# A change to a kernel

A Trainium2 kernel in Tile for eight cores. Each change is traced through the code before it is run; then its result is given, and at the end why.

## The inputs

From the reference program:

~~~python
kernel_name = 'mk_seq_preln_d1_jaxref_r4_332231'
_drawn_inputs = setup_float32
def setup_float32(seed: int=0):
    np.random.seed(seed)
    _w = jnp.asarray
    def _L0_attn_setup():
        import jax, jax.numpy as jnp
        import numpy as np
        B, S, QD = (2, 1024, 512)
        H, D = (32, 64)
        INNER = H * D
        key = jax.random.key(0)
        ks = jax.random.split(key, 6)
        scale = 1.0 / np.sqrt(QD)
        return {'hidden_states': jax.random.normal(ks[0], (B, S, QD), dtype=jnp.float32), 'Wq': jax.random.normal(ks[1], (QD, INNER), dtype=jnp.float32) * scale, 'Wk': jax.random.normal(ks[2], (QD, INNER), dtype=jnp.float32) * scale, 'Wv': jax.random.normal(ks[3], (QD, INNER), dtype=jnp.float32) * scale, 'Wo': jax.random.normal(ks[4], (INNER, QD), dtype=jnp.float32) * (1.0 / np.sqrt(INNER)), 'bo': jax.random.normal(ks[5], (QD,), dtype=jnp.float32) * 0.01}
    _L0_attn_in = _L0_attn_setup()
    def _L0_ffn_setup():
        import jax, jax.numpy as jnp
        import numpy as np
        E, TOP_K, D, H = (8, 2, 512, 352)
        B, S = (2, 512)
        key = jax.random.key(0)
        ks = jax.random.split(key, 8)
        x = jax.random.normal(ks[0], (B, S, D), dtype=jnp.float32)
        gate_w = jax.random.normal(ks[1], (E, D), dtype=jnp.float32) * (1.0 / np.sqrt(D))
        gate_b = jax.random.normal(ks[2], (E,), dtype=jnp.float32) * 0.01
        bias = jnp.zeros((E,), dtype=jnp.float32)
        w1 = jax.random.normal(ks[3], (E, H, D), dtype=jnp.float32) * (1.0 / np.sqrt(D))
        b1 = jax.random.normal(ks[4], (E, H), dtype=jnp.float32) * 0.01
        w2 = jax.random.normal(ks[5], (E, D, H), dtype=jnp.float32) * (1.0 / np.sqrt(H))
        b2 = jax.random.normal(ks[6], (E, D), dtype=jnp.float32) * 0.01
        return {'x': x, 'gate_w': gate_w, 'gate_b': gate_b, 'bias': bias, 'w1': w1, 'b1': b1, 'w2': w2, 'b2': b2}
    _L0_ffn_in = _L0_ffn_setup()
    _d = {'L0_attn_hidden_states': _L0_attn_in['hidden_states'], 'L0_attn_Wq': _L0_attn_in['Wq'], 'L0_attn_Wk': _L0_attn_in['Wk'], 'L0_attn_Wv': _L0_attn_in['Wv'], 'L0_attn_Wo': _L0_attn_in['Wo'], 'L0_attn_bo': _L0_attn_in['bo'], 'L0_ffn_gate_w': _L0_ffn_in['gate_w'], 'L0_ffn_gate_b': _L0_ffn_in['gate_b'], 'L0_ffn_bias': _L0_ffn_in['bias'], 'L0_ffn_w1': _L0_ffn_in['w1'], 'L0_ffn_b1': _L0_ffn_in['b1'], 'L0_ffn_w2': _L0_ffn_in['w2'], 'L0_ffn_b2': _L0_ffn_in['b2']}
    _x0 = _d['L0_attn_hidden_states']
    _d['L0_attn_hidden_states'] = jax.random.normal(jax.random.fold_in(jax.random.key(0), 1), (1, 2048, 512), dtype=_x0.dtype)
    del _x0
    return _d
def setup_float32(seed=0):
    import zlib
    import numpy as np
    out = dict(_drawn_inputs(seed))
    spreads = {'L0_ffn_bias': (0.0, 0.1)}
    factors = {'L0_ffn_b1': 8.0, 'L0_ffn_b2': 8.0}
    for name, (base, spread) in spreads.items():
        noise = np.random.default_rng([zlib.crc32(name.encode()), seed]).standard_normal(out[name].shape)
        drawn = base * np.exp(spread * noise) if base else spread * noise
        out[name] = jnp.asarray(drawn.astype(out[name].dtype))
    for name, factor in factors.items():
        out[name] = (out[name] * factor).astype(out[name].dtype)
    return out
def setup_inputs():
    return {k: jnp.asarray(v).astype(jnp.bfloat16) for k, v in setup_float32(0).items()}
~~~

## The kernel

This version passes the check below.

~~~python
from contextlib import ExitStack
from concourse import bass, mybir
F32 = mybir.dt.float32
BF16 = mybir.dt.bfloat16
U32 = mybir.dt.uint32
ALU = mybir.AluOpType
ACT = mybir.ActivationFunctionType
ENG = mybir.EngineType
CORES = ("core_a", "core_b", "hbm")
G = 2816
NT = 22
def input_shard_spec():
    return {
        "L0_attn_hidden_states": (None, CORES, None),
        "L0_ffn_w1": (None, None, CORES),
        "L0_ffn_w2": (None, CORES, None),
    }
def kernel(tc, ins, outs):
    nc = tc.nc
    x_d = ins["L0_attn_hidden_states"]
    out_d = outs[0]
    def after(later, earlier, why):
        tc.add_manual_dep(later.ins, earlier.ins.name,
                          mybir.DependencyInfo(mybir.DependencyClass.Sync, mybir.DependencyReason.DATA), reason=why)
    with ExitStack() as ctx:
        const = ctx.enter_context(tc.tile_pool(name="const", bufs=1))
        big = ctx.enter_context(tc.tile_pool(name="big", bufs=1))
        work = ctx.enter_context(tc.tile_pool(name="work", bufs=2))
        PS = bass.MemoryType.PSUM
        mm = ctx.enter_context(tc.tile_pool(name="mm", bufs=2, space=PS))
        nmp = ctx.enter_context(tc.tile_pool(name="nmp", bufs=2, space=PS))
        tpp = ctx.enter_context(tc.tile_pool(name="tpp", bufs=2, space=PS))
        ph1 = tc.alloc_tile_pool(name="ph1", bufs=1)
        kvr = big.tile([128, 1040], BF16, name="kvr")
        kvg = big.tile([128, 16, 65], BF16, name="kvg")
        w1a = big.tile([128, 4, G], BF16, name="w1a")
        w2a = big.tile([128, 8, NT, 64], BF16, name="w2a")
        og0 = big.tile([128, 8, 512], BF16, name="og0")
        PIECES = ((0, 4), (4, 6), (6, 8))
        og1 = [big.tile([128, 8, 64 * (b - a)], BF16, name=f"og1{a}") for a, b in PIECES]
        nc.scalar.preload_act_table_set("silu_and_others")
        xs = [const.tile([128, 512], BF16, name=f"xs{t}") for t in range(2)]
        for t in range(2):
            nc.sync.dma_start(out=xs[t][:], in_=x_d[0, t * 128:(t + 1) * 128, :])
        w = {}
        def load_w(nm, key, c, pool):
            tl = pool.tile([128, 4, 512], BF16, name=f"{nm}{c}")
            w[nm, c] = tl
            return nc.sync.dma_start(
                out=tl[:], in_=ins[key][:, c * 512:(c + 1) * 512].rearrange("(k p) n -> p k n", p=128))
        w1s = big.tile([128, NT, 64], BF16, name="w1s")
        w2s = big.tile([64, 8, 352], BF16, name="w2s")
        load_w("wk", "L0_attn_Wk", 0, ph1)
        load_w("wv", "L0_attn_Wv", 0, ph1)
        nc.sync.dma_start(out=w2s[:], in_=ins["L0_ffn_w2"].rearrange("e d h -> d e h"))
        last = None
        gw = const.tile([8, 512], BF16, name="gw")
        b1r = const.tile([NT, 128], BF16, name="b1r")
        b2s = const.tile([8, 512], BF16, name="b2s")
        bob = const.tile([128, 512], BF16, name="bob")
        gb2 = const.tile([128, 2, 8], BF16, name="gb2")
        for c in range(1, 4):
            load_w("wk", "L0_attn_Wk", c, ph1)
            if c == 2:
                nc.sync.dma_start(
                    out=w1s[:],
                    in_=ins["L0_ffn_w1"].rearrange("e h d -> (e h) d").rearrange("(t p) d -> p t d", p=128))
            load_w("wv", "L0_attn_Wv", c, ph1)
            if c == 3:
                nc.sync.dma_start(out=gw[:], in_=ins["L0_ffn_gate_w"][:, :])
                nc.sync.dma_start(out=b1r[:], in_=ins["L0_ffn_b1"][:, :].flatten().rearrange("(t p) -> t p", p=128))
                nc.sync.dma_start(out=bob[:], in_=ins["L0_attn_bo"][None, :].to_broadcast([128, 512]))
                nc.sync.dma_start(out=b2s[:], in_=ins["L0_ffn_b2"][:, :])
                nc.sync.dma_start(out=gb2[:, 0, :], in_=ins["L0_ffn_gate_b"][None, :].to_broadcast([128, 8]))
                nc.sync.dma_start(out=gb2[:, 1, :], in_=ins["L0_ffn_bias"][None, :].to_broadcast([128, 8]))
        for c in range(4):
            last = load_w("wq", "L0_attn_Wq", c, big)
        ident = const.tile([128, 128], BF16, name="ident")
        nc.gpsimd.memset(ident[:], 1.0)
        nc.gpsimd.affine_select(out=ident[:], in_=ident[:], pattern=[[1, 128]], base=0, channel_multiplier=-1,
                                compare_op=ALU.is_equal, fill=0.0)
        neghalf = const.tile([128, 1], F32, name="neghalf")
        nc.gpsimd.memset(neghalf[:], -0.5)
        half = const.tile([128, 1], F32, name="half")
        nc.gpsimd.memset(half[:], 0.5)
        warm = const.tile([128, 512], BF16, name="warm")
        nc.vector.memset(warm[:], 0.0)
        def ln_stats(src):
            st = work.tile([128, 6], F32, name="st")
            mv = work.tile([128, 2], F32, name="mv")
            rs = work.tile([128, 2], F32, name="rs")
            nc.vector.bn_stats(out=st[:], in_=src)
            nc.vector.bn_aggr(out=mv[:], in_=st[:])
            nc.vector.tensor_scalar_add(rs[:, 1:2], mv[:, 1:2], 1e-5)
            nc.gpsimd.tensor_tensor(rs[:, 0:1], rs[:, 1:2], neghalf[:], ALU.pow)
            return mv, rs
        xnT = big.tile([128, 4, 256], BF16, name="xnT")
        xn = []
        rs1 = [const.tile([128, 1], F32, name=f"rs1{t}") for t in range(2)]
        clamp = [const.tile([128, 1], F32, name=f"clamp{t}") for t in range(2)]
        for t in range(2):
            st = work.tile([128, 6], F32, name="st")
            mv = work.tile([128, 2], F32, name="mv")
            nc.vector.bn_stats(out=st[:], in_=xs[t][:])
            nc.vector.bn_aggr(out=mv[:], in_=st[:])
            xn.append(work.tile([128, 512], BF16, name="xn"))
            nc.vector.tensor_scalar_sub(xn[t][:], xs[t][:], mv[:, 0:1])
            v = work.tile([128, 1], F32, name="v")
            nc.vector.tensor_scalar_add(v[:], mv[:, 1:2], 1e-5)
            nc.gpsimd.tensor_tensor(rs1[t][:], v[:], neghalf[:], ALU.pow)
            nc.gpsimd.tensor_tensor(clamp[t][:], v[:], half[:], ALU.pow)
            nc.gpsimd.tensor_scalar_mul(clamp[t][:], clamp[t][:], 1e-6)
        K = [ph1.tile([128, 2048], BF16, name=f"K{t}") for t in range(2)]
        V = [ph1.tile([128, 16, 130], BF16, name=f"V{t}") for t in range(2)]
        for t in range(2):
            nc.gpsimd.memset(V[t][:].rearrange("p a (h e) -> p (a h) e", h=2)[:, :, 64:65], 1.0)
        sched = tc.manual_schedule(engines={ENG.PE})
        ctx.enter_context(sched)
        cc = ctx.enter_context(tc.collective(
            replica_groups=[list(range(8))],
            shared_outs=[kvr[:], kvg[:], w1a[:], w2a[:], og0[:], *[o[:] for o in og1]], sems=8))
        s_a2a, s_ag, s_w1, s_w2, s_o0, *s_o1 = cc.sems
        ps = mm.tile([128, 512], F32, name="ps")
        for i in range(8):
            nc.tensor.matmul(ps[:], lhsT=warm[:, 0:128], rhs=warm[:], start=True, stop=True)
        for t in range(2):
            tp = tpp.tile([128, 4, 128], BF16, name="tp")
            for k in range(4):
                nc.tensor.transpose(tp[:, k, :], xn[t][:, k * 128:(k + 1) * 128], ident[:])
            nc.scalar.copy(out=xnT[:, :, t * 128:(t + 1) * 128], in_=tp[:])
        pay = big.tile([128, 16, 65], BF16, name="pay")
        def proj_k(c):
            for t in range(2):
                ps = mm.tile([128, 512], F32, name="ps")
                for k in range(4):
                    nc.tensor.matmul(ps[:], lhsT=xnT[:, k, t * 128:(t + 1) * 128], rhs=w["wk", c][:, k, :],
                                     start=k == 0, stop=k == 3)
                nc.scalar.activation(out=K[t][:, c * 512:(c + 1) * 512], in_=ps[:], func=ACT.Relu,
                                     scale=rs1[t][:, 0:1])
        def proj_v(c):
            for t in range(2):
                ps = mm.tile([128, 512], F32, name="ps")
                for k in range(4):
                    nc.tensor.matmul(ps[:], lhsT=xnT[:, k, t * 128:(t + 1) * 128], rhs=w["wv", c][:, k, :],
                                     start=k == 0, stop=k == 3)
                nc.vector.tensor_scalar_mul(
                    V[t][:].rearrange("p a (h e) -> p (a h) e", h=2)[:, 8 * c:8 * c + 8, 0:64],
                    ps[:].rearrange("p (a e) -> p a e", a=8), rs1[t][:, 0:1])
        def kvpairs(c):
            ps = nmp.tile([128, 2, 512], F32, name="nm")
            for i in range(4):
                p = 4 * c + i
                for t in range(2):
                    for h in range(2):
                        nc.tensor.matmul(ps[64 * h:64 * h + 64, 0, 65 * i:65 * i + 65],
                                         lhsT=K[t][:, p * 128 + 64 * h:p * 128 + 64 * h + 64],
                                         rhs=V[t][:, p, 65 * h:65 * h + 65], start=t == 0, stop=t == 1,
                                         tile_position=(0, 64 * h))
            nc.vector.tensor_copy(out=pay[:, 4 * c:4 * c + 4, :],
                                  in_=ps[:, 0, 0:260].rearrange("p (a e) -> p a e", a=4))
        w2t = big.tile([128, NT, 64], BF16, name="w2t")
        w2sf = w2s[:].rearrange("p e h -> p (e h)")
        w1t = big.tile([64, G], BF16, name="w1t")
        def w2_tr(b):
            tp = tpp.tile([128, 11, 64], BF16, name="tp")
            for t in range(11):
                g = b * 11 + t
                nc.tensor.transpose(tp[:, t, :], w2sf[:, g * 128:(g + 1) * 128], ident[0:64, 0:64])
            nc.scalar.copy(out=w2t[:, b * 11:b * 11 + 11, :], in_=tp[:])
        def w1_tr(b):
            lo, hi = b * 8, min(NT, b * 8 + 8)
            tp = tpp.tile([128, 8, 128], BF16, name="tp")
            for t in range(lo, hi):
                nc.tensor.transpose(tp[0:64, t - lo, :], w1s[:, t, :], ident[:])
            nc.scalar.copy(out=w1t[:, lo * 128:hi * 128], in_=tp[0:64, 0:hi - lo, :].rearrange("p a b -> p (a b)"))
        proj_k(0)
        proj_v(0)
        proj_k(1)
        w2_tr(0)
        proj_v(1)
        kvpairs(0)
        w2_tr(1)
        proj_k(2)
        proj_v(2)
        kvpairs(1)
        proj_k(3)
        w1_tr(0)
        proj_v(3)
        w1_tr(1)
        kvpairs(2)
        w1_tr(2)
        n1 = 0
        def send_w1(k, dep):
            n = cc.remote_dma_broadcast_einops(w1a[:, k, :], w1t[16 * k:16 * k + 16, :], remote_sem=s_w1,
                                               repeat="R p c -> S (R p) c")
            after(cc.last_trigger, dep, "behind the loads")
            return n
        n1 += send_w1(0, last)
        selsum = const.tile([128, 16], BF16, name="selsum")
        sel32 = const.tile([128, 16], F32, name="sel32")
        nc.vector.reduce_sum(out=sel32[:], in_=ident[:].rearrange("a (r p) -> a p r", p=16), axis=mybir.AxisListType.X)
        nc.vector.tensor_copy(out=selsum[:], in_=sel32[:])
        selE = const.tile([8, 8, 128], BF16, name="selE")
        nc.gpsimd.memset(selE[:], 1.0)
        nc.gpsimd.affine_select(out=selE[:], in_=selE[:], pattern=[[1, 8], [0, 128]], base=0, channel_multiplier=-1,
                                compare_op=ALU.is_equal, fill=0.0)
        iota8 = const.tile([128, 8], F32, name="iota8")
        nc.gpsimd.iota(iota8[:], pattern=[[1, 8]], base=0, channel_multiplier=0, allow_small_or_imprecise_dtypes=True)
        xb = [const.tile([128, 512], F32, name=f"xb{t}") for t in range(2)]
        for t in range(2):
            nc.gpsimd.tensor_add(xb[t][:], xs[t][:], bob[:])
        gb = const.tile([128, 8], F32, name="gb")
        nc.gpsimd.tensor_add(gb[:], gb2[:, 0, :], gb2[:, 1, :])
        gwp = const.tile([8, 4, 8, 16], BF16, name="gwp")
        nc.gpsimd.tensor_copy(out=gwp[:], in_=gw[:].rearrange("e (r k q) -> e k r q", r=8, k=4))
        gwT = const.tile([128, 4, 8], BF16, name="gwT")
        b1T = const.tile([128, NT], F32, name="b1T")
        tp = tpp.tile([128, 4 * 8 + NT], BF16, name="tp")
        for k in range(4):
            nc.tensor.transpose(tp[:, 8 * k:8 * k + 8], gwp[:, k, :, :].rearrange("e r q -> e (r q)"), ident[0:8, 0:8])
        nc.tensor.transpose(tp[:, 32:32 + NT], b1r[:], ident[0:NT, 0:NT])
        nc.vector.tensor_copy(out=gwT[:].rearrange("p a b -> p (a b)"), in_=tp[:, 0:32])
        nc.vector.tensor_copy(out=b1T[:], in_=tp[:, 32:32 + NT])
        qT = big.tile([128, 16, 256], BF16, name="qT")
        def qproj(j):
            ps = mm.tile([128, 2, 256], F32, name="ps")
            for i in range(2):
                p = 2 * j + i
                for k in range(4):
                    nc.tensor.matmul(ps[:, i, :], lhsT=w["wq", p // 4][:, k, (p % 4) * 128:(p % 4 + 1) * 128],
                                     rhs=xnT[:, k, :], start=k == 0, stop=k == 3)
            nc.scalar.activation(out=qT[:, 2 * j:2 * j + 2, :], in_=ps[:], func=ACT.Relu)
        qproj(0)
        kvpairs(3)
        ph1.release()
        ph2 = ctx.enter_context(tc.tile_pool(name="ph2", bufs=1, reuse_waits="tile"))
        n = cc.remote_dma_broadcast_einops(kvr[:], pay[:].rearrange("p a e -> p (a e)"), remote_sem=s_a2a,
                                           rearrange="R (S p) c -> S (R p) c")
        x1 = cc.last_trigger
        cc.wait_inc(s_a2a, n, acquire=[kvr[:]])
        wo = []
        for c in range(4):
            wo.append(big.tile([128, 4, 512], BF16, name=f"wo{c}"))
        def load_wo(c, dep):
            d = nc.sync.dma_start(
                out=wo[c][:],
                in_=ins["L0_attn_Wo"][c * 512:(c + 1) * 512, :].rearrange("(k p) n -> p k n", p=128))
            after(d, dep, "behind the exchange")
            return d
        load_wo(0, x1)
        for j in range(1, 4):
            qproj(j)
        kv16 = big.tile([16, 1040], BF16, name="kv16")
        ps = nmp.tile([128, 2, 512], F32, name="nm")
        ps2 = mm.tile([128, 512], F32, name="ps")
        for i, (lo, n) in enumerate(((0, 512), (512, 512), (1024, 16))):
            o = ps[0:16, i, 0:n] if i < 2 else ps2[0:16, 0:n]
            nc.tensor.matmul(o, lhsT=selsum[:], rhs=kvr[:, lo:lo + n], start=True, stop=True)
        nc.vector.tensor_copy(out=kv16[:, 0:1024], in_=ps[0:16, :, :].rearrange("p a b -> p (a b)"))
        nc.vector.tensor_copy(out=kv16[:, 1024:1040], in_=ps2[0:16, 0:16])
        n = cc.remote_dma_broadcast_einops(kvg[:].rearrange("p a e -> p (a e)"), kv16[:], remote_sem=s_ag,
                                           repeat="R p c -> S (R p) c")
        x2t = cc.last_trigger
        cc.wait_inc(s_ag, n, acquire=[kvg[:]])
        for c in range(1, 4):
            d = load_wo(c, x2t)
        for k in range(1, 4):
            n1 += send_w1(k, d)
        cc.wait_inc(s_w1, n1, acquire=[w1a[:]])
        n2 = cc.remote_dma_broadcast_einops(
            w2a[:].rearrange("p r a b -> p r (a b)"), w2t[:].rearrange("p a b -> p (a b)"), remote_sem=s_w2,
            repeat="R p c -> S p R c")
        cc.wait_inc(s_w2, n2, acquire=[w2a[:]])
        qproj(4)
        qproj(5)
        aT = [ph2.tile([128, 16, 128], BF16, name=f"aT{t}") for t in range(2)]
        aN = [ph2.tile([128, 16, 2, 64], BF16, name=f"aN{t}") for t in range(2)]
        def attn(t, p0, n):
            ps = nmp.tile([128, 2, 512], F32, name="nm")
            for i in range(n):
                for h in range(2):
                    nc.tensor.matmul(ps[:, h, 65 * i:65 * i + 65],
                                     lhsT=qT[64 * h:64 * h + 64, p0 + i, t * 128:(t + 1) * 128],
                                     rhs=kvg[64 * h:64 * h + 64, p0 + i, :], start=True, stop=True,
                                     tile_position=(64 * h, 0))
            pv = ps[:, :, 0:65 * n].rearrange("p h (a e) -> p h a e", e=65)
            rc = work.tile([128, 2, 6], F32, name="rc")
            nc.vector.tensor_scalar_max(rc[:, :, 0:n], pv[:, :, :, 64], clamp[t][:, 0:1])
            nc.vector.reciprocal(rc[:, :, 0:n], rc[:, :, 0:n])
            nc.vector.tensor_mul(aN[t][:, p0:p0 + n, :, :].rearrange("p a h e -> p h a e"), pv[:, :, :, 0:64],
                                 rc[:, :, 0:n].unsqueeze(3).to_broadcast([128, 2, n, 64]))
        def attn_tr(t, b):
            tp = tpp.tile([128, 8, 128], BF16, name="tp")
            for i in range(8):
                nc.tensor.transpose(tp[:, i, :], aN[t][:, b * 8 + i, :, :].rearrange("p h e -> p (h e)"), ident[:])
            nc.scalar.copy(out=aT[t][:, b * 8:b * 8 + 8, :], in_=tp[:])
        x2 = [ph2.tile([128, 512], F32, name=f"x2{t}") for t in range(2)]
        xT = [ph2.tile([128, 4, 128], BF16, name=f"xT{t}") for t in range(2)]
        xTl = [ph2.tile([128, 4, 128], BF16, name=f"xTl{t}") for t in range(2)]
        cT = [ph2.tile([8, 128], BF16, name=f"cT{t}") for t in range(2)]
        cb = [ph2.tile([128, 8, 128], BF16, name=f"cb{t}") for t in range(2)]
        hs = [ph2.tile([128, NT, 128], BF16, name=f"hs{t}") for t in range(2)]
        hw = [ph2.tile([128, NT, 128], BF16, name=f"hw{t}") for t in range(2)]
        acc = {}
        def wo_mm(t, lo, hi):
            if lo == 0:
                acc[t] = mm.tile([128, 512], F32, name="ps")
            for p in range(lo, hi):
                nc.tensor.matmul(acc[t][:], lhsT=aT[t][:, p, :], rhs=wo[p // 4][:, p % 4, :],
                                 start=p == 0, stop=p == 15)
        hilo = {}
        def ln2(t):
            nc.vector.tensor_add(x2[t][:], acc[t][:], xb[t][:])
            mv, rs = ln_stats(x2[t][:])
            hi = work.tile([128, 4, 8, 16], BF16, name="hi")
            lo = work.tile([128, 4, 8, 16], BF16, name="lo")
            perm = "p (r k q) -> p k r q"
            nc.vector.tensor_scalar(out=hi[:], in0=x2[t][:].rearrange(perm, r=8, k=4), scalar1=mv[:, 0:1],
                                    scalar2=rs[:, 0:1], op0=ALU.subtract, op1=ALU.mult)
            x32 = work.tile([128, 512], F32, name="x32")
            nc.gpsimd.tensor_scalar(out=x32[:], in0=x2[t][:], scalar1=mv[:, 0:1], scalar2=rs[:, 0:1],
                                    op0=ALU.subtract, op1=ALU.mult)
            nc.gpsimd.tensor_sub(lo[:], x32[:].rearrange(perm, r=8, k=4), hi[:])
            hilo[t] = hi, lo
        def ln2_tr(t, which):
            src, dst = hilo[t][which], (xT, xTl)[which][t]
            tp = tpp.tile([128, 4, 128], BF16, name="tp")
            for k in range(4):
                nc.tensor.transpose(tp[:, k, :], src[:, k, :, :].rearrange("p r q -> p (r q)"), ident[:])
            nc.scalar.copy(out=dst[:], in_=tp[:])
        cbl = {}
        def score(t):
            sps = tpp.tile([128, 8], F32, name="tp")
            n = 0
            for src in (xT[t], xTl[t]):
                for k in range(4):
                    nc.tensor.matmul(sps[:], lhsT=src[:, k, :], rhs=gwT[:, k, :], start=n == 0, stop=n == 7)
                    n += 1
            sc = work.tile([128, 8], F32, name="sc")
            nc.vector.tensor_add(sc[:], sps[:], gb[:])
            m8 = work.tile([128, 8], F32, name="m8")
            ix = work.tile([128, 8], U32, name="ix")
            ixf = work.tile([128, 2], F32, name="ixf")
            nc.vector.max(out=m8[:], in_=sc[:])
            df = work.tile([128, 1], F32, name="df")
            nc.vector.tensor_sub(df[:], m8[:, 0:1], m8[:, 1:2])
            nc.vector.max_index(out=ix[:], in_max=m8[:], in_values=sc[:])
            nc.vector.tensor_copy(out=ixf[:], in_=ix[:, 0:2])
            th = work.tile([128, 1], F32, name="th")
            nc.scalar.activation(out=th[:], in_=df[:], func=ACT.Tanh, scale=0.5)
            pp = work.tile([128, 2], F32, name="pp")
            nc.vector.tensor_scalar(out=pp[:, 0:1], in0=th[:], scalar1=0.5, scalar2=0.5, op0=ALU.mult, op1=ALU.add)
            nc.vector.tensor_scalar(out=pp[:, 1:2], in0=th[:], scalar1=-0.5, scalar2=0.5, op0=ALU.mult, op1=ALU.add)
            c1 = work.tile([128, 8], F32, name="c1")
            c2 = work.tile([128, 8], F32, name="c2")
            cbl[t] = work.tile([128, 8], BF16, name="cb16")
            nc.vector.tensor_scalar(out=c1[:], in0=iota8[:], scalar1=ixf[:, 0:1], scalar2=pp[:, 0:1],
                                    op0=ALU.is_equal, op1=ALU.mult)
            nc.vector.tensor_scalar(out=c2[:], in0=iota8[:], scalar1=ixf[:, 1:2], scalar2=pp[:, 1:2],
                                    op0=ALU.is_equal, op1=ALU.mult)
            nc.vector.tensor_add(cbl[t][:], c1[:], c2[:])
        def comb_t(t):
            tp = tpp.tile([8, 128], BF16, name="tp")
            nc.tensor.transpose(tp[:], cbl[t][:], ident[:])
            nc.vector.tensor_copy(out=cT[t][:], in_=tp[:])
        def comb_b(t):
            ps = nmp.tile([128, 8, 128], F32, name="nm")
            for e in range(8):
                nc.tensor.matmul(ps[:, e, :], lhsT=selE[:, e, :], rhs=cT[t][:], start=True, stop=True)
            nc.scalar.copy(out=cb[t][:], in_=ps[:])
        def s1(t, b):
            lo, hi = 4 * b, min(NT, 4 * b + 4)
            ps = mm.tile([128, 4, 128], F32, name="ps")
            for tt in range(lo, hi):
                for k in range(4):
                    nc.tensor.matmul(ps[:, tt - lo, :], lhsT=w1a[:, k, tt * 128:(tt + 1) * 128], rhs=xT[t][:, k, :],
                                     start=k == 0, stop=k == 3)
            for tt in range(lo, hi):
                nc.scalar.activation(out=hs[t][:, tt, :], in_=ps[:, tt - lo, :], func=ACT.Silu, bias=b1T[:, tt:tt + 1])
        def weigh(t):
            for tt in range(NT):
                e0, e1 = (tt * 128) // 352, (tt * 128 + 127) // 352
                nc.vector.tensor_mul(hw[t][:, tt, :], hs[t][:, tt, :], cb[t][:, e1, :])
                if e0 != e1:
                    a = e1 * 352 - tt * 128
                    nc.vector.tensor_mul(hw[t][0:a, tt, :], hs[t][0:a, tt, :], cb[t][0:a, e0, :])
        def s2(t, r0, r1):
            n = r1 - r0
            ps = nmp.tile([128, 2, 512], F32, name="nm")
            o = ps[:, 0, 0:64 * n]
            nc.tensor.matmul(o, lhsT=cT[t][:], rhs=b2s[:, 64 * r0:64 * r1], start=True, stop=False)
            for tt in range(NT):
                nc.tensor.matmul(o.rearrange("p (r d) -> p r d", r=n), lhsT=hw[t][:, tt, :],
                                 rhs=w2a[:, r0:r1, tt, :], start=False, stop=tt == NT - 1)
            ob = work.tile([128, 512], BF16, name="ob")
            nc.vector.tensor_add(ob[:, 0:64 * n], o, x2[t][:, 64 * r0:64 * r1])
            return ob
        def emit(t, ob, c0, c1, og, s):
            n = cc.remote_dma_broadcast_einops(og[:], ob[:, 0:c1 - c0], remote_sem=s, repeat="R p c -> S p R c")
            cc.wait_inc(s, n, acquire=[og[:]])
            nc.sync.dma_start(out=out_d[0, :, c0:c1].rearrange("(r t p) d -> t p r d", r=8, t=2)[t], in_=og[:])
        attn(0, 0, 6)
        attn(0, 6, 6)
        qproj(6)
        qproj(7)
        attn(0, 12, 4)
        attn_tr(0, 0)
        attn(1, 0, 6)
        attn_tr(0, 1)
        wo_mm(0, 0, 8)
        attn(1, 6, 6)
        wo_mm(0, 8, 12)
        attn(1, 12, 4)
        attn_tr(1, 0)
        wo_mm(0, 12, 16)
        attn_tr(1, 1)
        ln2(0)
        wo_mm(1, 0, 16)
        ln2(1)
        ln2_tr(0, 0)
        s1(0, 0)
        s1(0, 1)
        ln2_tr(0, 1)
        s1(0, 2)
        score(0)
        s1(0, 3)
        ln2_tr(1, 0)
        s1(0, 4)
        comb_t(0)
        s1(0, 5)
        comb_b(0)
        weigh(0)
        s1(1, 0)
        ln2_tr(1, 1)
        s1(1, 1)
        score(1)
        ob = s2(0, 0, 8)
        emit(0, ob, 0, 512, og0, s_o0)
        comb_t(1)
        s1(1, 2)
        comb_b(1)
        s1(1, 3)
        s1(1, 4)
        s1(1, 5)
        weigh(1)
        for (r0, r1), og, sem in zip(PIECES, og1, s_o1):
            emit(1, s2(1, r0, r1), 64 * r0, 64 * r1, og, sem)
~~~

## The check

Each version is built for the chip and then run in the instruction-level simulator with its race detector on. The run must end, and the outputs must be finite and agree with the reference within bounds. A version can fail by a data race, a semaphore race, a deadlock, NaN or inf, wrong values, a read of memory that it has not written, or a refusal by the build. The simulator fills memory that was never written with NaN and refuses most reads of bytes that still belong to an earlier tile. Tile gives a tile its slot at its first write; tiles of one tag take their slots in the order in which the code first writes them, while other ready work may be reordered; a deadlock over slots is found when the kernel is built.

## Change 1, to the kernel above

~~~diff
--- before.py
+++ after.py
@@ -48,29 +48,35 @@
             w[nm, c] = tl
             return nc.sync.dma_start(
                 out=tl[:], in_=ins[key][:, c * 512:(c + 1) * 512].rearrange("(k p) n -> p k n", p=128))
-        w1s = big.tile([128, NT, 64], BF16, name="w1s")
-        w2s = big.tile([64, 8, 352], BF16, name="w2s")
+        w1s = big.tile([128, 11, 2, 64], BF16, name="w1s")
+        w2s = big.tile([128, 4, 352], BF16, name="w2s")
         load_w("wk", "L0_attn_Wk", 0, ph1)
         load_w("wv", "L0_attn_Wv", 0, ph1)
-        nc.sync.dma_start(out=w2s[:], in_=ins["L0_ffn_w2"].rearrange("e d h -> d e h"))
+        for a in range(2):
+            nc.sync.dma_start(out=w2s[64 * a:64 * a + 64, :, :],
+                              in_=ins["L0_ffn_w2"][4 * a:4 * a + 4].rearrange("e d h -> d e h"))
         last = None
         gw = const.tile([8, 512], BF16, name="gw")
-        b1r = const.tile([NT, 128], BF16, name="b1r")
-        b2s = const.tile([8, 512], BF16, name="b2s")
+        b1r = const.tile([128, 128], BF16, name="b1r")
+        b2s = const.tile([128, 512], BF16, name="b2s")
+        nc.vector.memset(b1r[:], 0.0)
+        nc.vector.memset(b2s[:], 0.0)
         bob = const.tile([128, 512], BF16, name="bob")
         gb2 = const.tile([128, 2, 8], BF16, name="gb2")
         for c in range(1, 4):
             load_w("wk", "L0_attn_Wk", c, ph1)
             if c == 2:
-                nc.sync.dma_start(
-                    out=w1s[:],
-                    in_=ins["L0_ffn_w1"].rearrange("e h d -> (e h) d").rearrange("(t p) d -> p t d", p=128))
+                for a in range(2):
+                    nc.sync.dma_start(
+                        out=w1s[:, :, a, :],
+                        in_=ins["L0_ffn_w1"][4 * a:4 * a + 4].rearrange("e h d -> (e h) d").rearrange(
+                            "(j p) d -> p j d", p=128))
             load_w("wv", "L0_attn_Wv", c, ph1)
             if c == 3:
                 nc.sync.dma_start(out=gw[:], in_=ins["L0_ffn_gate_w"][:, :])
-                nc.sync.dma_start(out=b1r[:], in_=ins["L0_ffn_b1"][:, :].flatten().rearrange("(t p) -> t p", p=128))
+                nc.sync.dma_start(out=b1r[0:NT, :], in_=ins["L0_ffn_b1"][:, :].flatten().rearrange("(t p) -> t p", p=128))
                 nc.sync.dma_start(out=bob[:], in_=ins["L0_attn_bo"][None, :].to_broadcast([128, 512]))
-                nc.sync.dma_start(out=b2s[:], in_=ins["L0_ffn_b2"][:, :])
+                nc.sync.dma_start(out=b2s[0:8, :], in_=ins["L0_ffn_b2"][:, :])
                 nc.sync.dma_start(out=gb2[:, 0, :], in_=ins["L0_ffn_gate_b"][None, :].to_broadcast([128, 8]))
                 nc.sync.dma_start(out=gb2[:, 1, :], in_=ins["L0_ffn_bias"][None, :].to_broadcast([128, 8]))
         for c in range(4):
@@ -146,61 +152,62 @@
                 nc.vector.tensor_scalar_mul(
                     V[t][:].rearrange("p a (h e) -> p (a h) e", h=2)[:, 8 * c:8 * c + 8, 0:64],
                     ps[:].rearrange("p (a e) -> p a e", a=8), rs1[t][:, 0:1])
-        def kvpairs(c):
+        def kvpairs(g):
             ps = nmp.tile([128, 2, 512], F32, name="nm")
-            for i in range(4):
-                p = 4 * c + i
-                for t in range(2):
-                    for h in range(2):
-                        nc.tensor.matmul(ps[64 * h:64 * h + 64, 0, 65 * i:65 * i + 65],
-                                         lhsT=K[t][:, p * 128 + 64 * h:p * 128 + 64 * h + 64],
-                                         rhs=V[t][:, p, 65 * h:65 * h + 65], start=t == 0, stop=t == 1,
-                                         tile_position=(0, 64 * h))
-            nc.vector.tensor_copy(out=pay[:, 4 * c:4 * c + 4, :],
-                                  in_=ps[:, 0, 0:260].rearrange("p (a e) -> p a e", a=4))
+            for c in range(2):
+                for i in range(4):
+                    p = 8 * g + 4 * c + i
+                    for t in range(2):
+                        for h in range(2):
+                            nc.tensor.matmul(ps[64 * h:64 * h + 64, c, 65 * i:65 * i + 65],
+                                             lhsT=K[t][:, p * 128 + 64 * h:p * 128 + 64 * h + 64],
+                                             rhs=V[t][:, p, 65 * h:65 * h + 65], start=t == 0, stop=t == 1,
+                                             tile_position=(0, 64 * h))
+            nc.vector.tensor_copy(out=pay[:, 8 * g:8 * g + 8, :].rearrange("p (c a) e -> p c (a e)", c=2),
+                                  in_=ps[:, :, 0:260])
         w2t = big.tile([128, NT, 64], BF16, name="w2t")
         w2sf = w2s[:].rearrange("p e h -> p (e h)")
-        w1t = big.tile([64, G], BF16, name="w1t")
+        w1t = big.tile([128, 11, 128], BF16, name="w1t")
+        HALVES = ((0, 6), (6, 11))
         def w2_tr(b):
-            tp = tpp.tile([128, 11, 64], BF16, name="tp")
-            for t in range(11):
-                g = b * 11 + t
-                nc.tensor.transpose(tp[:, t, :], w2sf[:, g * 128:(g + 1) * 128], ident[0:64, 0:64])
-            nc.scalar.copy(out=w2t[:, b * 11:b * 11 + 11, :], in_=tp[:])
+            lo, hi = HALVES[b]
+            tp = tpp.tile([128, 6, 128], BF16, name="tp")
+            for j in range(lo, hi):
+                nc.tensor.transpose(tp[:, j - lo, :], w2sf[:, j * 128:(j + 1) * 128], ident[:])
+            nc.scalar.copy(out=w2t[:].rearrange("p (a j) d -> p j a d", a=2)[:, lo:hi, :, :],
+                           in_=tp[:, 0:hi - lo, :].rearrange("p j (a d) -> p j a d", a=2))
         def w1_tr(b):
-            lo, hi = b * 8, min(NT, b * 8 + 8)
-            tp = tpp.tile([128, 8, 128], BF16, name="tp")
-            for t in range(lo, hi):
-                nc.tensor.transpose(tp[0:64, t - lo, :], w1s[:, t, :], ident[:])
-            nc.scalar.copy(out=w1t[:, lo * 128:hi * 128], in_=tp[0:64, 0:hi - lo, :].rearrange("p a b -> p (a b)"))
+            lo, hi = HALVES[b]
+            tp = tpp.tile([128, 6, 128], BF16, name="tp")
+            for j in range(lo, hi):
+                nc.tensor.transpose(tp[:, j - lo, :], w1s[:, j, :, :].rearrange("p a d -> p (a d)"), ident[:])
+            nc.vector.tensor_copy(out=w1t[:, lo:hi, :], in_=tp[:, 0:hi - lo, :])
         proj_k(0)
         proj_v(0)
         proj_k(1)
+        proj_v(1)
         w2_tr(0)
-        proj_v(1)
+        proj_k(2)
         kvpairs(0)
+        proj_v(2)
         w2_tr(1)
-        proj_k(2)
-        proj_v(2)
-        kvpairs(1)
         proj_k(3)
-        w1_tr(0)
         proj_v(3)
-        w1_tr(1)
-        kvpairs(2)
-        w1_tr(2)
         n1 = 0
-        def send_w1(k, dep):
-            n = cc.remote_dma_broadcast_einops(w1a[:, k, :], w1t[16 * k:16 * k + 16, :], remote_sem=s_w1,
-                                               repeat="R p c -> S (R p) c")
-            after(cc.last_trigger, dep, "behind the loads")
+        def send_w1(kk, dep=None):
+            a, k = divmod(kk, 4)
+            n = cc.remote_dma_broadcast_einops(
+                w1a[:, k, a * 1408:a * 1408 + 1408],
+                w1t[16 * kk:16 * kk + 16, :, :].rearrange("p j c -> p (j c)"), remote_sem=s_w1,
+                repeat="R p c -> S (R p) c")
+            if dep is not None:
+                after(cc.last_trigger, dep, "behind the loads")
             return n
-        n1 += send_w1(0, last)
         selsum = const.tile([128, 16], BF16, name="selsum")
         sel32 = const.tile([128, 16], F32, name="sel32")
         nc.vector.reduce_sum(out=sel32[:], in_=ident[:].rearrange("a (r p) -> a p r", p=16), axis=mybir.AxisListType.X)
         nc.vector.tensor_copy(out=selsum[:], in_=sel32[:])
-        selE = const.tile([8, 8, 128], BF16, name="selE")
+        selE = const.tile([128, 8, 128], BF16, name="selE")
         nc.gpsimd.memset(selE[:], 1.0)
         nc.gpsimd.affine_select(out=selE[:], in_=selE[:], pattern=[[1, 8], [0, 128]], base=0, channel_multiplier=-1,
                                 compare_op=ALU.is_equal, fill=0.0)
@@ -211,16 +218,23 @@
             nc.gpsimd.tensor_add(xb[t][:], xs[t][:], bob[:])
         gb = const.tile([128, 8], F32, name="gb")
         nc.gpsimd.tensor_add(gb[:], gb2[:, 0, :], gb2[:, 1, :])
-        gwp = const.tile([8, 4, 8, 16], BF16, name="gwp")
-        nc.gpsimd.tensor_copy(out=gwp[:], in_=gw[:].rearrange("e (r k q) -> e k r q", r=8, k=4))
+        gwp = const.tile([128, 4, 8, 16], BF16, name="gwp")
+        nc.gpsimd.memset(gwp[:], 0.0)
+        nc.gpsimd.tensor_copy(out=gwp[0:8], in_=gw[:].rearrange("e (r k q) -> e k r q", r=8, k=4))
+        cT = [const.tile([128, 128], BF16, name=f"cT{t}") for t in range(2)]
+        cbl = [const.tile([128, 128], BF16, name=f"cbl{t}") for t in range(2)]
+        for t in range(2):
+            nc.gpsimd.memset(cbl[t][:], 0.0)
         gwT = const.tile([128, 4, 8], BF16, name="gwT")
         b1T = const.tile([128, NT], F32, name="b1T")
-        tp = tpp.tile([128, 4 * 8 + NT], BF16, name="tp")
-        for k in range(4):
-            nc.tensor.transpose(tp[:, 8 * k:8 * k + 8], gwp[:, k, :, :].rearrange("e r q -> e (r q)"), ident[0:8, 0:8])
-        nc.tensor.transpose(tp[:, 32:32 + NT], b1r[:], ident[0:NT, 0:NT])
-        nc.vector.tensor_copy(out=gwT[:].rearrange("p a b -> p (a b)"), in_=tp[:, 0:32])
-        nc.vector.tensor_copy(out=b1T[:], in_=tp[:, 32:32 + NT])
+        def small_tr():
+            tp = tpp.tile([128, 4 * 8 + NT], F32, name="tp")
+            for k in range(4):
+                nc.tensor.matmul(tp[:, 8 * k:8 * k + 8], lhsT=gwp[:, k, :, :].rearrange("e r q -> e (r q)"),
+                                 rhs=ident[:, 0:8], start=True, stop=True)
+            nc.tensor.matmul(tp[:, 32:32 + NT], lhsT=b1r[:], rhs=ident[:, 0:NT], start=True, stop=True)
+            nc.vector.tensor_copy(out=gwT[:].rearrange("p a b -> p (a b)"), in_=tp[:, 0:32])
+            nc.vector.tensor_copy(out=b1T[:], in_=tp[:, 32:32 + NT])
         qT = big.tile([128, 16, 256], BF16, name="qT")
         def qproj(j):
             ps = mm.tile([128, 2, 256], F32, name="ps")
@@ -231,32 +245,37 @@
                                      rhs=xnT[:, k, :], start=k == 0, stop=k == 3)
             nc.scalar.activation(out=qT[:, 2 * j:2 * j + 2, :], in_=ps[:], func=ACT.Relu)
         qproj(0)
-        kvpairs(3)
+        kvpairs(1)
         ph1.release()
         ph2 = ctx.enter_context(tc.tile_pool(name="ph2", bufs=1, reuse_waits="tile"))
-        n = cc.remote_dma_broadcast_einops(kvr[:], pay[:].rearrange("p a e -> p (a e)"), remote_sem=s_a2a,
-                                           rearrange="R (S p) c -> S (R p) c")
-        x1 = cc.last_trigger
-        cc.wait_inc(s_a2a, n, acquire=[kvr[:]])
         wo = []
         for c in range(4):
             wo.append(big.tile([128, 4, 512], BF16, name=f"wo{c}"))
-        def load_wo(c, dep):
+        def load_wo(c, dep=None):
             d = nc.sync.dma_start(
                 out=wo[c][:],
                 in_=ins["L0_attn_Wo"][c * 512:(c + 1) * 512, :].rearrange("(k p) n -> p k n", p=128))
-            after(d, dep, "behind the exchange")
+            if dep is not None:
+                after(d, dep, "behind the exchange")
             return d
-        load_wo(0, x1)
-        for j in range(1, 4):
-            qproj(j)
+        load_wo(0)
+        n = cc.remote_dma_broadcast_einops(kvr[:], pay[:].rearrange("p a e -> p (a e)"), remote_sem=s_a2a,
+                                           rearrange="R (S p) c -> S (R p) c")
+        cc.wait_inc(s_a2a, n, acquire=[kvr[:]])
+        w1_tr(0)
+        qproj(1)
+        w1_tr(1)
+        qproj(2)
+        small_tr()
+        n1 = send_w1(0)
         kv16 = big.tile([16, 1040], BF16, name="kv16")
         ps = nmp.tile([128, 2, 512], F32, name="nm")
         ps2 = mm.tile([128, 512], F32, name="ps")
         for i, (lo, n) in enumerate(((0, 512), (512, 512), (1024, 16))):
             o = ps[0:16, i, 0:n] if i < 2 else ps2[0:16, 0:n]
             nc.tensor.matmul(o, lhsT=selsum[:], rhs=kvr[:, lo:lo + n], start=True, stop=True)
-        nc.vector.tensor_copy(out=kv16[:, 0:1024], in_=ps[0:16, :, :].rearrange("p a b -> p (a b)"))
+        nc.scalar.copy(out=kv16[:, 0:512], in_=ps[0:16, 0, :])
+        nc.vector.tensor_copy(out=kv16[:, 512:1024], in_=ps[0:16, 1, :])
         nc.vector.tensor_copy(out=kv16[:, 1024:1040], in_=ps2[0:16, 0:16])
         n = cc.remote_dma_broadcast_einops(kvg[:].rearrange("p a e -> p (a e)"), kv16[:], remote_sem=s_ag,
                                            repeat="R p c -> S (R p) c")
@@ -264,13 +283,16 @@
         cc.wait_inc(s_ag, n, acquire=[kvg[:]])
         for c in range(1, 4):
             d = load_wo(c, x2t)
-        for k in range(1, 4):
-            n1 += send_w1(k, d)
+        for kk in range(1, 3):
+            n1 += send_w1(kk)
+        for kk in range(3, 8):
+            n1 += send_w1(kk, d)
         cc.wait_inc(s_w1, n1, acquire=[w1a[:]])
         n2 = cc.remote_dma_broadcast_einops(
             w2a[:].rearrange("p r a b -> p r (a b)"), w2t[:].rearrange("p a b -> p (a b)"), remote_sem=s_w2,
             repeat="R p c -> S p R c")
         cc.wait_inc(s_w2, n2, acquire=[w2a[:]])
+        qproj(3)
         qproj(4)
         qproj(5)
         aT = [ph2.tile([128, 16, 128], BF16, name=f"aT{t}") for t in range(2)]
@@ -295,12 +317,11 @@
                 nc.tensor.transpose(tp[:, i, :], aN[t][:, b * 8 + i, :, :].rearrange("p h e -> p (h e)"), ident[:])
             nc.scalar.copy(out=aT[t][:, b * 8:b * 8 + 8, :], in_=tp[:])
         x2 = [ph2.tile([128, 512], F32, name=f"x2{t}") for t in range(2)]
-        xT = [ph2.tile([128, 4, 128], BF16, name=f"xT{t}") for t in range(2)]
-        xTl = [ph2.tile([128, 4, 128], BF16, name=f"xTl{t}") for t in range(2)]
-        cT = [ph2.tile([8, 128], BF16, name=f"cT{t}") for t in range(2)]
+        xT = ph2.tile([128, 4, 2, 128], BF16, name="xT")
+        xTl = ph2.tile([128, 4, 2, 128], BF16, name="xTl")
         cb = [ph2.tile([128, 8, 128], BF16, name=f"cb{t}") for t in range(2)]
-        hs = [ph2.tile([128, NT, 128], BF16, name=f"hs{t}") for t in range(2)]
-        hw = [ph2.tile([128, NT, 128], BF16, name=f"hw{t}") for t in range(2)]
+        hs = ph2.tile([128, NT, 2, 128], BF16, name="hs")
+        hw = ph2.tile([128, NT, 2, 128], BF16, name="hw")
         acc = {}
         def wo_mm(t, lo, hi):
             if lo == 0:
@@ -318,23 +339,25 @@
             nc.vector.tensor_scalar(out=hi[:], in0=x2[t][:].rearrange(perm, r=8, k=4), scalar1=mv[:, 0:1],
                                     scalar2=rs[:, 0:1], op0=ALU.subtract, op1=ALU.mult)
             x32 = work.tile([128, 512], F32, name="x32")
-            nc.gpsimd.tensor_scalar(out=x32[:], in0=x2[t][:], scalar1=mv[:, 0:1], scalar2=rs[:, 0:1],
+            nc.vector.tensor_scalar(out=x32[:], in0=x2[t][:], scalar1=mv[:, 0:1], scalar2=rs[:, 0:1],
                                     op0=ALU.subtract, op1=ALU.mult)
-            nc.gpsimd.tensor_sub(lo[:], x32[:].rearrange(perm, r=8, k=4), hi[:])
+            nc.vector.tensor_sub(lo[:], x32[:].rearrange(perm, r=8, k=4), hi[:])
             hilo[t] = hi, lo
         def ln2_tr(t, which):
-            src, dst = hilo[t][which], (xT, xTl)[which][t]
+            src, dst = hilo[t][which], (xT, xTl)[which]
             tp = tpp.tile([128, 4, 128], BF16, name="tp")
             for k in range(4):
                 nc.tensor.transpose(tp[:, k, :], src[:, k, :, :].rearrange("p r q -> p (r q)"), ident[:])
-            nc.scalar.copy(out=dst[:], in_=tp[:])
-        cbl = {}
+            if t == 0 and which == 0:
+                nc.scalar.copy(out=dst[:, :, t, :], in_=tp[:])
+            else:
+                nc.vector.tensor_copy(out=dst[:, :, t, :], in_=tp[:])
         def score(t):
             sps = tpp.tile([128, 8], F32, name="tp")
             n = 0
-            for src in (xT[t], xTl[t]):
-                for k in range(4):
-                    nc.tensor.matmul(sps[:], lhsT=src[:, k, :], rhs=gwT[:, k, :], start=n == 0, stop=n == 7)
+            for src in (xT, xTl):
+                for k in range(4):
+                    nc.tensor.matmul(sps[:], lhsT=src[:, k, t, :], rhs=gwT[:, k, :], start=n == 0, stop=n == 7)
                     n += 1
             sc = work.tile([128, 8], F32, name="sc")
             nc.vector.tensor_add(sc[:], sps[:], gb[:])
@@ -353,44 +376,53 @@
             nc.vector.tensor_scalar(out=pp[:, 1:2], in0=th[:], scalar1=-0.5, scalar2=0.5, op0=ALU.mult, op1=ALU.add)
             c1 = work.tile([128, 8], F32, name="c1")
             c2 = work.tile([128, 8], F32, name="c2")
-            cbl[t] = work.tile([128, 8], BF16, name="cb16")
             nc.vector.tensor_scalar(out=c1[:], in0=iota8[:], scalar1=ixf[:, 0:1], scalar2=pp[:, 0:1],
                                     op0=ALU.is_equal, op1=ALU.mult)
             nc.vector.tensor_scalar(out=c2[:], in0=iota8[:], scalar1=ixf[:, 1:2], scalar2=pp[:, 1:2],
                                     op0=ALU.is_equal, op1=ALU.mult)
-            nc.vector.tensor_add(cbl[t][:], c1[:], c2[:])
+            nc.vector.tensor_add(cbl[t][:, 0:8], c1[:], c2[:])
         def comb_t(t):
-            tp = tpp.tile([8, 128], BF16, name="tp")
+            tp = tpp.tile([128, 128], BF16, name="tp")
             nc.tensor.transpose(tp[:], cbl[t][:], ident[:])
             nc.vector.tensor_copy(out=cT[t][:], in_=tp[:])
         def comb_b(t):
             ps = nmp.tile([128, 8, 128], F32, name="nm")
             for e in range(8):
                 nc.tensor.matmul(ps[:, e, :], lhsT=selE[:, e, :], rhs=cT[t][:], start=True, stop=True)
-            nc.scalar.copy(out=cb[t][:], in_=ps[:])
+            nc.vector.tensor_copy(out=cb[t][:], in_=ps[:])
         def s1(t, b):
-            lo, hi = 4 * b, min(NT, 4 * b + 4)
+            lo = 4 * b
             ps = mm.tile([128, 4, 128], F32, name="ps")
+            for tt in range(lo, lo + 4):
+                for k in range(4):
+                    nc.tensor.matmul(ps[:, tt - lo, :], lhsT=w1a[:, k, tt * 128:(tt + 1) * 128], rhs=xT[:, k, t, :],
+                                     start=k == 0, stop=k == 3)
+            for tt in range(lo, lo + 4):
+                nc.scalar.activation(out=hs[:, tt, t, :], in_=ps[:, tt - lo, :], func=ACT.Silu,
+                                     bias=b1T[:, tt:tt + 1])
+        def s1j(lo):
+            ps = mm.tile([128, 2, 256], F32, name="ps")
+            for tt in range(lo, lo + 2):
+                for k in range(4):
+                    nc.tensor.matmul(ps[:, tt - lo, :], lhsT=w1a[:, k, tt * 128:(tt + 1) * 128],
+                                     rhs=xT[:, k, :, :].rearrange("p t c -> p (t c)"), start=k == 0, stop=k == 3)
+            for tt in range(lo, lo + 2):
+                nc.scalar.activation(out=hs[:, tt, :, :].rearrange("p t c -> p (t c)"), in_=ps[:, tt - lo, :],
+                                     func=ACT.Silu, bias=b1T[:, tt:tt + 1])
+        def weigh(t, lo, hi):
             for tt in range(lo, hi):
-                for k in range(4):
-                    nc.tensor.matmul(ps[:, tt - lo, :], lhsT=w1a[:, k, tt * 128:(tt + 1) * 128], rhs=xT[t][:, k, :],
-                                     start=k == 0, stop=k == 3)
-            for tt in range(lo, hi):
-                nc.scalar.activation(out=hs[t][:, tt, :], in_=ps[:, tt - lo, :], func=ACT.Silu, bias=b1T[:, tt:tt + 1])
-        def weigh(t):
-            for tt in range(NT):
                 e0, e1 = (tt * 128) // 352, (tt * 128 + 127) // 352
-                nc.vector.tensor_mul(hw[t][:, tt, :], hs[t][:, tt, :], cb[t][:, e1, :])
+                nc.vector.tensor_mul(hw[:, tt, t, :], hs[:, tt, t, :], cb[t][:, e1, :])
                 if e0 != e1:
                     a = e1 * 352 - tt * 128
-                    nc.vector.tensor_mul(hw[t][0:a, tt, :], hs[t][0:a, tt, :], cb[t][0:a, e0, :])
+                    nc.vector.tensor_mul(hw[0:a, tt, t, :], hs[0:a, tt, t, :], cb[t][0:a, e0, :])
         def s2(t, r0, r1):
             n = r1 - r0
             ps = nmp.tile([128, 2, 512], F32, name="nm")
             o = ps[:, 0, 0:64 * n]
             nc.tensor.matmul(o, lhsT=cT[t][:], rhs=b2s[:, 64 * r0:64 * r1], start=True, stop=False)
             for tt in range(NT):
-                nc.tensor.matmul(o.rearrange("p (r d) -> p r d", r=n), lhsT=hw[t][:, tt, :],
+                nc.tensor.matmul(o.rearrange("p (r d) -> p r d", r=n), lhsT=hw[:, tt, t, :],
                                  rhs=w2a[:, r0:r1, tt, :], start=False, stop=tt == NT - 1)
             ob = work.tile([128, 512], BF16, name="ob")
             nc.vector.tensor_add(ob[:, 0:64 * n], o, x2[t][:, 64 * r0:64 * r1])
@@ -415,33 +447,33 @@
         wo_mm(0, 12, 16)
         attn_tr(1, 1)
         ln2(0)
-        wo_mm(1, 0, 16)
+        wo_mm(1, 0, 12)
+        ln2_tr(0, 0)
+        wo_mm(1, 12, 16)
         ln2(1)
-        ln2_tr(0, 0)
         s1(0, 0)
         s1(0, 1)
         ln2_tr(0, 1)
         s1(0, 2)
         score(0)
-        s1(0, 3)
         ln2_tr(1, 0)
-        s1(0, 4)
+        s1(1, 0)
         comb_t(0)
-        s1(0, 5)
+        s1(1, 1)
         comb_b(0)
-        weigh(0)
-        s1(1, 0)
         ln2_tr(1, 1)
-        s1(1, 1)
+        s1(1, 2)
         score(1)
-        ob = s2(0, 0, 8)
-        emit(0, ob, 0, 512, og0, s_o0)
+        s1j(12)
+        s1j(14)
+        weigh(0, 0, 16)
+        s1j(16)
         comb_t(1)
-        s1(1, 2)
+        s1j(18)
         comb_b(1)
-        s1(1, 3)
-        s1(1, 4)
-        s1(1, 5)
-        weigh(1)
+        s1j(20)
+        weigh(0, 16, NT)
+        emit(0, s2(0, 0, 8), 0, 512, og0, s_o0)
+        weigh(1, 0, NT)
         for (r0, r1), og, sem in zip(PIECES, og1, s_o1):
             emit(1, s2(1, r0, r1), 64 * r0, 64 * r1, og, sem)
~~~

### Trace

1. Hunks in order.
- Loads: `w1s` becomes [128, 11, 2, 64] and `w2s` [128, 4, 352], each filled by two DMAs. `b1r` and `b2s` grow to 128 partitions, with memsets.
- `kvpairs(g)` covers eight pairs in two banks of one `nm` tile. `w2_tr` and `w1_tr` transpose full 128x128 blocks, and `w1t` is [128, 11, 128].
- `send_w1(kk)` sends eight half-rows on `s_w1`, with an optional dependency.
- `selE` and `gwp` get 128 partitions; `cT` and `cbl` move to `const`; `small_tr` uses matmuls into an F32 `tp`.
- `load_wo(0)` and early sends lose their manual edges, PE work is reordered, and the `kv16` copy is split between two engines.
- `xT`, `xTl`, `hs`, `hw` merge both token halves. Some copies and LN arithmetic move to the Vector engine. `s1j` runs 256 columns, `weigh` takes a range, and the tail is reordered.

2. Does the w1 layout keep its meaning? For half a, experts 4a..4a+3 give 4·352 = 1408 = 11·128 rows, so `"(j p) d -> p j d"` fits. Block j, `w1s[:, j, :, :]`, has columns (a d); its transpose has partition 64a+d and column p. `w1t[64a+d, j, p]` therefore holds row a·1408 + 128j + p. For kk=0, a=0 and k=0: partitions 0..15, target columns 0..1407. For kk=3, k=3: partitions 48..63. For kk=7, a=1 and k=3: partitions 112..127 and columns 1408..2815. Receiver partition 16R+p carries d = 64R+16k+p as before, matching the `(r k q)` permutation of x and gate weights. All of `w1a` is covered.

3. Does w2 agree? Partition 64a+d holds expert 4a+e. Block j transposed has columns (a d), and `"p (a j) d -> p j a d"` sends it to tile index 11a+j. For j=10, a=1 this is 21. `HALVES` yields 6 and 5 blocks; the second copy slices `tp[:, 0:5, :]`, so the unwritten sixth block is not read. The tile is 6·128·2 = 1536 bytes, inside one 2 KiB bank.

4. Do the zero-padded operands contain unwritten rows? `b1r` and `b2s` are memset whole before the DMAs write rows 0:22 and 0:8; Tile orders these overlapping writes. `gwp` is memset before `gwp[0:8]` is filled. `cbl[t]` is memset whole, and `score` writes columns 0:8, so the transpose gives `cT` zero rows 8..127. `selE` comes from memset and affine_select on all partitions; rows 8 and up never meet e = p and become 0. Thus `lhsT=cT[t], rhs=b2s` adds zeros and no NaN. The padded question closes with `nc.gpsimd.memset(cbl[t][:], 0.0)` and its three companions.

5. `small_tr`: `lhsT=gwp[:, k]`, `rhs=ident[:, 0:8]` gives out[m, e] = gwp[e, m], the former transpose. `b1r` with `ident[:, 0:22]` gives `b1T` [128, 22]. The F32 tile uses 216 bytes. Each group is one matmul with start and stop, so a later start in the bank clears bits that no open group needs. It is called before any `score` or `s1`.

6. `kvpairs` PSUM: could one start destroy another's sum? For i=0 the order is t0h0, t0h1, t1h0, t1h1. The Trainium skill's PSUM page says a start clears bits for the bank and the quadrants written; h=0 writes quadrants 0 and 1, h=1 writes 2 and 3. Both groups close before i=1 starts. Bank c=1 is separate. The last trip, g=1, c=1, i=3, is p=15 at columns 195..259. The copy takes [128, 2, 260] into `pay[:, 8g:8g+8, :]` viewed as [128, 2, 260]. Inputs: `kvpairs(0)` needs K and V chunks 0 and 1, written by `proj_v(1)` at the latest; `kvpairs(1)` needs chunks 2 and 3, written by `proj_v(3)`. Both calls follow.

7. `ph1.release()`: do later lines touch `ph1`? `w1_tr`, `small_tr` and `qproj` read `w1s`, `b1r`, `gwp`, `wq` and `xnT`, which live in `big` or `const`. No `ph1` read moved behind it.

8. Space: `w2s` and `w1t` each fall from 5632 to 2816 bytes. `const` gains `cT` and `cbl`, 1024 bytes, of which 512 leave `ph2`. The merged tiles keep their sums. No growth in total.

9. Semaphores: `n1 = send_w1(0)`, then kk 1..2 and 3..7 add in, eight sends in all, before the only wait, `cc.wait_inc(s_w1, n1, acquire=[w1a[:]])`. No partial threshold exists that different increments could satisfy. Could dropping `last` or `x1` expose a buffer? `w1a` and `wo0` are `big` tiles with no earlier occupant, and Tile still orders the source `w1t` after both vector copies. Do the edges form a cycle? Sends 3..7 wait on `d`, which waits on `x2t`, the all-gather trigger, and that trigger needs neither those sends nor the `s_w1` wait. How the hidden collective code orders triggers on its queue is not printed.

10. `kv16` split: Scalar reads `ps[0:16, 0, :]`, Vector reads `ps[0:16, 1, :]`, which are different 2 KiB banks, and `ps2` is a third. The PSUM page counts even two reads of one bank and quadrant as a collision; these differ by bank. The destination columns 0..511, 512..1023, 1024..1039 cover all 1040.

11. PE order and slots. `mm`: `acc[0]` and `acc[1]` hold the two slots; `s1(0,0)` waits for `ln2(0)`, which needs only finished `wo_mm(0)`. `ln2_tr(0, 0)` inside the `wo_mm(1)` chain writes a `tp` bank, not the accumulating bank, so no bits of `acc[1]` are cleared; it needs `hi` from `ln2(0)`, already fed. `tp`: `score(0)`, `ln2_tr(1,0)`, `comb_t(0)` each wait on Vector or Scalar readers whose PE inputs come earlier. `comb_t(1)` follows `score(1)`, and `weigh(0, 0, 16)` needs `s1j(14)`, issued before it. No cycle appears.

12. Tail coverage: `s1` b=0..2 gives tiles 0..11 for both halves; `s1j` at 12, 14, 16, 18, 20 gives 12..21. `s1(1, 0)` follows `ln2_tr(1, 0)`, and `s1j(12)` follows both `ln2_tr(·, 0)` calls. One `s1j` tile is 2·256·4 = 2048 bytes, a full bank; groups run k=0..3 one after another. `weigh(0)` splits 0..15 and 16..21, and the second comes after `s1j(20)`. At tt=2, e0=0, e1=1, a=96: rows 0..95 are rewritten with expert 0, as intended. `s2` then reads a fully written `hw[:, :, t, :]`.

13. Operand legality: new Vector copies read PSUM and write SBUF; `x32` and `lo` become ordinary Vector ops with pointer scalars starting at partition 0. No GpSimd instruction takes PSUM. `xT[:, k, :, :]` merges to 256 contiguous elements. Names `cT`, `cbl`, `hs`, `xT` are all defined before use.

14. Weighing: no printed fault survives. The riskiest new access is the read of `w1a` assembled from eight half-row broadcasts; the wait on the full `n1` with `acquire=[w1a[:]]` closes it. Residual doubt is the unprinted collective code's handling of eight sends. The forecast is a pass.

Verdict before the run: it passes the check (chance of passing: 86 in 100).

### Result

The version passed the check.

## Why change 1 passed

A near version read memory that it had not written, or went out of bounds:

~~~text
concourse.bass_interp.WorkerFailure: Worker process crashed during simulation: 1 (exit code 1), 2 (exit code 1), 3 (exit code 1), 4 (exit code 1), 5 (exit code 1), 6 (exit code 1), 7 (exit code 1), 8 (exit code 1)
Worker 1 raised RuntimeError: Attempt to read data for sbuf tensor hs_577 (id: 89) accessed memory that's potentially conflicting with
- K1_208 (line 119, id: 53)
(The other workers' errors are in this exception's `raised`, and on stderr.)
~~~

From that version to this one:

~~~diff
--- before.py
+++ after.py
@@ -410,6 +410,6 @@
                 nc.scalar.activation(out=hs[:, tt, :, :].rearrange("p t c -> p (t c)"), in_=ps[:, tt - lo, :],
                                      func=ACT.Silu, bias=b1T[:, tt:tt + 1])
-        def weigh(t):
-            for tt in range(NT):
+        def weigh(t, lo, hi):
+            for tt in range(lo, hi):
                 e0, e1 = (tt * 128) // 352, (tt * 128 + 127) // 352
                 nc.vector.tensor_mul(hw[:, tt, t, :], hs[:, tt, t, :], cb[t][:, e1, :])
@@ -467,5 +467,5 @@
         s1j(12)
         s1j(14)
-        weigh(0)
+        weigh(0, 0, 16)
         s1j(16)
         comb_t(1)
@@ -473,6 +473,7 @@
         comb_b(1)
         s1j(20)
+        weigh(0, 16, NT)
         emit(0, s2(0, 0, 8), 0, 512, og0, s_o0)
-        weigh(1)
+        weigh(1, 0, NT)
         for (r0, r1), og, sem in zip(PIECES, og1, s_o1):
             emit(1, s2(1, r0, r1), 64 * r0, 64 * r1, og, sem)
~~~

The place that could most easily have broken is the read of `hs` in `weigh`. Tile orders a read after writes that the code has already issued; a write issued later cannot supply it.

Before `weigh(0, 0, 16)`, the calls `s1(0, 0)`, `s1(0, 1)`, `s1(0, 2)`, `s1j(12)` and `s1j(14)` have written tiles 0 to 15 of token half 0. Tiles 16 to 21 come from `s1j(16)`, `s1j(18)` and `s1j(20)`, and only then does `weigh(0, 16, NT)` read them. `s2(0, 0, 8)` follows and finds all 22 tiles of `hw`. `weigh(1, 0, NT)` stands after `s1j(20)` too.

In the near version `weigh(0)` ran over `range(NT)` directly after `s1j(14)`. Its trips 16 to 21 read `hs` slices whose writers stood further down. `hs` is a `ph2` tile, opened after `ph1.release()`, so those bytes could still belong to `K1`, a `ph1` tile. The message names exactly this pair, a read of `hs` that conflicts with `K1`. It names no slice; tile 16 is the likely first one. In the kernel before the change, `weigh(0)` stood after `s1(0, 5)`, the last writer of that half. The rule comes from the code order and the check's stated refusal of such reads.

On a chip. No chip run of this version is shown, and a pass in the simulator leaves that open.

The trace in hindsight. The forecast was right. Steps 11 and 12 decided it: step 11 has `weigh(0, 0, 16)` need `s1j(14)`, issued before it, and step 12 splits the tiles into 0 to 15 and 16 to 21, with the second part after `s1j(20)`. Step 14 named the `w1a` broadcasts as the riskiest access, while the near version broke at `hs`. One detail of step 13 is off: only `x32` takes pointer scalars, while `lo` comes from `nc.vector.tensor_sub`, which has none. Nothing rests on it. Step 9 left the collective code's trigger order open as not printed; the pass settles that doubt for the simulator only.

To carry over. When a producer loop is regrouped and its consumer is moved among the producer's calls, list which tile indices have been written at each consumer call and compare them with the consumer's range.
